# A change to a kernel

A Trainium2 kernel in raw Bass. Each change is traced through the code before it is run; then its result is given, and at the end why.

## The inputs

From the reference program:

~~~python
kernel_name = 'mk_gnn_resnorm_d1_gnn_r32_35d9a3'
~~~

The reference program's inputs, by name, type and shape:

~~~text
x: float32 [3125, 128]
src: int32 [53125]
dst: int32 [53125]
edge_attr_64: float32 [53125, 64]
L0_gnn_W1: float32 [320, 128]
L0_gnn_b1: float32 [128]
L0_gnn_W2: float32 [128, 128]
L0_gnn_b2: float32 [128]
L0_gnn_Wg: float32 [256, 128]
L0_gnn_bg: float32 [128]
L0_gnn_Wt: float32 [256, 128]
L0_gnn_bt: float32 [128]
L0_gnn_gamma: float32 [128]
L0_gnn_beta: float32 [128]
~~~

## The kernel

This version passes the check below. Parts that the changes do not touch are left out, as marked.

~~~python
from contextlib import ExitStack
import numpy as np
import concourse.bass as bass
from concourse import mybir
ALU = mybir.AluOpType
ACT = mybir.ActivationFunctionType
AX = mybir.AxisListType
F32 = mybir.dt.float32
I32 = mybir.dt.int32
F32R = mybir.dt.float32r
BF16 = mybir.dt.bfloat16
U16 = mybir.dt.uint16
P = 128
D = 128
DE = 64
WIN = 64
EPS = 1e-5
NG = 4
GT = 4
TILES = NG * GT
LAG = 2
CLOSE = 3
BR = 128
HI, LO, SOME, EACH = 0, 32, 64, 96
PICKED = (1, 3)
PIECES = 3
SPAN = 5
# ... lines 28 to 32 left out
def gnn_kernel(nc, x, xT, src_pt, dst_pt, dst_flat, base_tab, open_tab, efT,
               W1, b1, W2T, b2, Wg, bg, Wt, bt, gamma, beta, out):
    N = out.shape[0]
    NP = x.shape[0]
    NB, NT, ITERS = shapes(N, dst_pt.shape[1] * P)
    FINAL = ITERS - 1
    assert NP == NB * P and D == P
    NBASE = base_tab.shape[1]
    ROWS_LAST = N - (NB - 1) * P
    SUMS = 2
    LAST = NB - 1
# ... lines 44 to 46 left out
    NQ = len(PICKED)
    PC = GT - 1
    HALF = NB // 2
    with ExitStack() as ctx:
        def sb(name, shape, dt=F32):
            return ctx.enter_context(nc.sbuf_tensor(name, shape, dt))
        def ps(name, shape):
            return ctx.enter_context(nc.psum_tensor(name, shape, F32))
        def sem(name):
            return ctx.enter_context(nc.semaphore(name))
# ... lines 57 to 60 left out
        x_all = sb("x_all", [P, NB, D])
# ... lines 62 to 70 left out
        vec_parts = sb("vec_parts", [1, PIECES, 4 * D], BF16)
# ... lines 72 to 80 left out
        ident = sb("ident", [P, P])
# ... lines 82 to 85 left out
        base_f = sb("base_f", [P, NBASE])
        base_col = sb("base_col", [P, NBASE])
        slack = sb("slack", [P, NBASE])
        rel = sb("rel", [P, NT])
        dst_f = sb("dst_f", [P, NT])
        red = sb("red", [P, 4])
        bad = sb("bad", [P, 4])
        flag = sb("flag", [1, 1], I32)
        aggcnt = sb("aggcnt", [P, 2, NP])
        pst = sb("pst", [P, 2, NB, D])
        idx = sb("idx", [P, NG, GT], I32)
        lhs = sb("lhs", [P, NG, GT * P])
# ... lines 98 to 103 stand in the diff
        onehot = sb("onehot", [P, NG, GT, WIN])
        h = sb("h", [P, NG, GT, D])
        parts = sb("parts", [P, PIECES, NB, D], BF16)
        rest = xT_all[:, :].rearrange("p (b f) -> p b f", f=D)
        node_ids = sb("node_ids", [P, NB, P], U16)
        node_p = sb("node_p", [P, 1])
        src_f = sb("src_f", [P, NQ, ITERS])
        src16 = sb("src16", [ITERS, NQ * P], U16)
        srcb = [sb(f"srcb{q}", [P, P], U16) for q in range(NQ)]
        pick = [sb(f"pick{q}", [P, NB, P], BF16) for q in range(NQ)]
        xT_blk = [sb(f"xT_blk{s}", [P, P]) for s in range(NS)]
        ablk = [sb(f"ablk{s}", [P, P]) for s in range(NS)]
# ... lines 116 to 146 left out
        pre = [ps(f"pre{j}", [P, GT * D]) for j in range(NG)]
        pagg = [ps(f"pagg{r}", [P, 512]) for r in range(SUMS)]
        pnx = ps("pnx", [P, 512])
        pna = ps("pna", [P, 512])
        pflag = pagg[1]
# ... lines 152 to 155 left out
        banks = pre + pagg[0:1]
        XCH = 4
        NCH = -(-NB // XCH)
# ... lines 159 to 190 left out
        src16_out = sem("src16_out")
        srcb_in = [sem(f"srcb_in{q}") for q in range(NQ)]
        part_ready = [sem(f"part_ready{k}") for k in range(PIECES)]
        rest_ready = sem("rest_ready")
        pick_ready = [sem(f"pick_ready{q}") for q in range(NQ)]
        turn_done = sem("turn_done")
        rowsT_ready = sem("rowsT_ready")
        away_ready = sem("away_ready")
        ohT_ready = sem("ohT_ready")
        cnt_half = sem("cnt_half")
        cnt_kept = sem("cnt_kept")
        vec_split = sem("vec_split")
        bias_in = sem("bias_in")
        cnt_ready = sem("cnt_ready")
        oh_ready = sem("oh_ready")
        pre_done = sem("pre_done")
        sum_done = sem("sum_done")
# ... lines 208 to 213 stand in the diff
        ablk_ready = sem("ablk_ready")
        node_x_mm = sem("node_x_mm")
        node_mm = sem("node_mm")
        xg_ready = sem("xg_ready")
        gt_ready = sem("gt_ready")
        th_ready = sem("th_ready")
        upd_ready = sem("upd_ready")
        chain = [sem(f"chain{s}") for s in range(NS)]
        cblk_ready = sem("cblk_ready")
        out_ready = sem("out_ready")
        out_done = sem("out_done")
        g_idx_half = sem("g_idx_half")
# ... lines 226 to 237 left out
        def first(b):
            return isinstance(b, int) and b == 0
        def in_turn(b):
            return (b, 0, b)
# ... lines 242 to 244 left out
        def near(i, j, d):
            up, jj = divmod(j + d, NG)
            ii = i + up if up else i
            if isinstance(ii, int) and not 0 <= ii < ITERS:
                return None
            return ii, jj
        def out_buffer(b):
            return oblk_end[b - (LAST + 1 - OWN)] if isinstance(b, int) and b > LAST - OWN else oblk
        def closed(i, back=0):
            b = i - (LAG + back)
            return None if isinstance(b, int) and b < 0 else b
        def run_iterations(eng, body, between={}):
# ... lines 257 to 260 left out
            with eng.Fori(LAG + 3, FINAL) as i:
                body(i)
            body(FINAL)
        def gathers(j):
            return GT - 1 if j in PICKED else GT
        def gathered(i, j):
            return 16 * GT + i * (16 * gathers(j))
        def load_edges(eng, i, j):
            e0 = (i * TILES + j * GT) * P
            eng.dma_start(dstb[DE:P, j, :],
                          dst_flat[0:1, bass.ds(e0, GT * P)].to_broadcast([WIN, GT * P])).then_inc(edges_in[j], 16)
            eng.dma_start(lhs[0:DE, j, :], efT[:, bass.ds(e0, GT * P)]).then_inc(edges_in[j], 16)
        def load_base(eng, i, j):
            return eng.value_load(base_i[0:1, bass.ds(i * NG + j, 1)], min_val=0, max_val=N)
        def out_store(eng, b):
            eng.wait_ge(out_ready, b + 1)
            if isinstance(b, int) and b == LAST:
# ... lines 278 to 280 left out
        def loop_blocks(eng, stage):
            stage(0)
            with eng.Fori(1, NB - 1) as b:
                stage(b)
            stage(NB - 1)
        @block.sync
        def _(sp):
            sp.dma_start(w1s[:, :], W1[0:D, :]).then_inc(w1s_in, 16)
            for c in range(NCH):
                lo, hi = c * XCH * P, min((c + 1) * XCH, NB) * P
                sp.dma_start(xT_all[:, lo:hi], xT[:, lo:hi]).then_inc(xT_in[c], 16)
            sp.dma_start(w1d[:, :], W1[D:2 * D, :]).then_inc(w1d_in, 16)
            sp.dma_start(b1_bc[:, :], b1.to_broadcast([P, D])).then_inc(b1_in, 16)
            sp.dma_start(win[0:DE, :, :], W1[2 * D:2 * D + DE, :].rearrange("k (a n) -> k a n", a=1)
                         .to_broadcast([DE, NG, D])).then_inc(win_in, 16)
            for t, (table, ready, sent) in enumerate(((psrc_d, psrc_sb, psrc_out), (pdst_d, pdst_sb, pdst_out))):
                for c0, c1 in STORES:
                    lo, hi = c0 * XCH, min(c1 * XCH, NB)
                    sp.wait_ge(ready, c1)
                    sp.dma_start(table.rearrange("(b p) f -> p b f", p=P)[:, lo:hi, :],
                                 pst[:, t, lo:hi, :]).then_inc(sent, 16)
            sp.wait_ge(src16_ready, 1)
            sp.dma_start(src16_d, src16[:, :]).then_inc(src16_out, 16)
            def load_sources(i, j):
                q = PICKED.index(j)
                if not (isinstance(i, int) and i == 1):
                    take_waits(sp)
                    sp.wait_ge(pick_ready[q], i - 1)
                sp.dma_start(srcb[q][:, :],
                             src16_d[bass.ds(i, 1), q * P:(q + 1) * P].to_broadcast([P, P])).then_inc(srcb_in[q], 16)
            def block_load(b, s=0):
                if not first(b) and s == 0:
                    sp.wait_ge(node_x_mm, b)
                sent = blk_in[s]
                sp.dma_start(xT_blk[s][:, :], xT[:, bass.ds(b * P, P)]).then_inc(sent, 16)
                sp.dma_start(x_all[:, bass.ds(b, 1), :].rearrange("p a f -> p (a f)"),
                             x[bass.ds(b * P, P), :]).then_inc(sent, 16)
            def body(i):
                for j in range(NG):
                    if not first(i):
                        sp.wait_ge(pre_done, i * NG + (j - NG + 1))
                    if not first(i) and j + 1 in PICKED:
                        load_sources(i, j + 1)
                    base = load_base(sp, i, j)
                    if not first(i):
                        load_edges(sp, i, j)
                    if first(i) and j == 0:
                        sp.wait_ge(pdst_out, 16 * len(STORES))
                    sp.dma_start(win[DE:P, j, :], pdst_d[bass.ds(base, WIN), :]).then_inc(window_in[j], 16)
                    if j == 1 and closed(i, 1) is not None:
                        block_load(closed(i, 1))
            sp.wait_ge(win_in, 16)
            sp.wait_ge(src16_out, 16)
            sp.wait_ge(flag_ready, 1)
            bad_v = sp.value_load(flag[0:1, 0:1], min_val=0, max_val=3 * P)
            with sp.If(bad_v == 0):
                run_iterations(sp, body)
                block_load(LAST - 1)
                block_load(LAST, LAST_S)
                for b in range(LAST - 3, LAST + 1):
                    out_store(sp, b)
            with sp.Else():
                def load_tile(t):
                    if not isinstance(t, int):
                        sp.wait_ge(g_pre, t)
                    sp.dma_start(sef[:, :], efT[:, bass.ds(t * P, P)]).then_inc(g_ef, 16)
                load_tile(0)
                with sp.Fori(1, NT) as t:
                    load_tile(t)
                loop_blocks(sp, block_load)
            sp.wait_ge(out_done, 16 * NB)
        @block.gpsimd
        def _(pool):
            nc.gpsimd.iota(iota_i[:, :], pattern=[[1, P]], base=0, channel_multiplier=0).then_inc(iota_ready, 1)
            nc.gpsimd.iota(node_i[:, :], pattern=[[0, 1]], base=WIN, channel_multiplier=-1).then_inc(iota_ready, 1)
            pool.wait_ge(src_in, 16)
            for j in range(NG):
                for c in range(GT):
                    nc.gpsimd.indirect_dma_start(
                        out=gath[:, j, c, :], out_offset=None, in_=x,
                        in_offset=bass.IndirectOffsetOnAxis(ap=src_i[:, j * GT + c:j * GT + c + 1], axis=0)
# ... lines 362 to 364 left out
            def body(i):
                if first(i):
                    return
                for j in range(NG):
                    if isinstance(i, int) and i == 1:
# ... lines 370 to 382 left out
            with pool.Else():
                pool.wait_ge(pdst_out, 16 * len(STORES))
                def gather_tile(t):
                    pool.wait_ge(g_idx, t + 1)
                    if not isinstance(t, int):
# ... lines 388 to 397 left out
        def _(act):
# ... lines 399 to 405 left out
            nc.scalar.activation(idx[:, :, :], src_i[:, TILES:2 * TILES].rearrange("p (j c) -> p j c", c=GT),
                                 ACT.Copy).then_inc(idx_ready, 1)
            for j in range(NG):
                load_edges(act, 0, j)
            nc.scalar.activation(aggcnt[:, 0, :].rearrange("p (b f) -> p b f", f=P),
                                 ones[:, :].rearrange("p (a f) -> p a f", a=1).to_broadcast([P, NB, P]),
                                 ACT.Copy, scale=0.0).then_inc(zero_ready, 1)
# ... lines 413 to 420 left out
            def halve():
                act.wait_ge(wgt_in, 16 * 8)
                for w in (wx[:, 0:D], wa[:, 0:D], vec[0:1, 2 * D:3 * D]):
                    nc.scalar.activation(w, w, ACT.Copy, scale=0.5).then_inc(half, 1)
            def keep_fold():
                act.wait_ge(fold_mm, 1)
                nc.scalar.activation(w2a[:, :], pfold[:, 0:2 * D], ACT.Copy).then_inc(fold_ready, 1)
                nc.scalar.activation(vec[0:1, 0:2 * D], pfold[0:1, 2 * D:4 * D], ACT.Copy).then_inc(fold_ready, 1)
            def place_bias():
                act.wait_ge(vec_split, 4)
                act.wait_ge(vec_zero, 2)
                for row, lo in ((SOME, 0), (EACH, 2 * D)):
                    act.dma_start(biasw[row:row + PIECES, 0:2 * D],
                                  vec_parts[0:1, :, lo:lo + 2 * D]).then_inc(bias_in, 16)
            act.wait_ge(flag_ready, 1)
            bad_v = act.value_load(flag[0:1, 0:1], min_val=0, max_val=3 * P)
            def stage_copy(b, s, m):
                if not first(m):
                    act.wait_ge(node_mm, b)
                nc.scalar.activation(ablk[s][:, :], aggcnt[:, 0, bass.ds(b * P, P)], ACT.Copy).then_inc(ablk_ready, 1)
            def stage_xg(b, s, m):
                act.wait_ge(node_x_mm, b + 1)
                if not first(m):
                    act.wait_ge(gt_ready, b)
                nc.scalar.activation(xg[s][:, :], px[s][:, 0:2 * D], ACT.Copy).then_inc(xg_ready, 1)
            def stage_tanh(b, s, m):
                act.wait_ge(gt_ready, b + 1)
                if not first(m):
                    act.wait_ge(upd_ready, b)
                nc.scalar.activation(th[s][:, :], gt[s][:, :], ACT.Tanh).then_inc(th_ready, 1)
            def onehot_T(i, j):
                act.wait_ge(edges_in[j], i * 32 + 32)
                nc.scalar.activation(lhs[DE:P, j, :], dstb[DE:P, j, :], ACT.Abs,
                                     bias=base_col[DE:P, bass.ds(i * NG + j, 1)]).then_inc(away_ready, 1)
                act.wait_ge(away_ready, i * NG + (j + 1))
                nc.scalar.activation(lhs[DE:P, j, :], lhs[DE:P, j, :], ACT.Relu, bias=1.0,
                                     scale=-1.0, accum_out=cnt_win[DE:P, j:j + 1]).then_inc(ohT_ready, 1)
            def next_idx(i, j):
# ... lines 459 to 464 stand in the diff
                else:
                    act.wait_ge(sum_done, i * NG + (j + 1 - NG))
                    act.wait_ge(agg_done, i * NG + (j + 1 - NG))
                nc.scalar.activation(h[:, j, :, :], pre[j][:, :].rearrange("p (c f) -> p c f", f=D),
                                     ACT.Silu).then_inc(h_ready, 1)
                act.wait_ge(ohT_ready, i * NG + (j + 1))
                nc.scalar.activation(cnt_use[DE:P, j, 0:1], cnt_win[DE:P, j:j + 1], ACT.Copy).then_inc(cnt_half, 1)
                act.wait_ge(cnt_half, i * NG + (j + 1))
                nc.scalar.activation(cnt_use[DE:P, j, 1:2], cnt_use[DE:P, j, 0:1], ACT.Identity,
                                     bias=cnt_win[DE:P, j:j + 1], scale=-1.0).then_inc(cnt_kept, 1)
            def body(i):
# ... lines 476 to 481 stand in the diff
                        stage_xg(*in_turn(closed(i)))
# ... lines 483 to 495 stand in the diff
                        stage_tanh(*in_turn(closed(i, 1)))
                    if j == 1 and closed(i, 3) is not None:
                        out_store(act, closed(i, 3))
                    if isinstance(i, int) and i == 2 and j == 1:
                        place_bias()
            with act.If(bad_v == 0):
                act.wait_ge(psrc_sb, NCH)
                nc.scalar.activation(parts[:, 0, :, :], pst[:, 0, :, :], ACT.Copy).then_inc(part_ready[0], 1)
                for j in range(NG):
                    onehot_T(0, j)
                load_weights()
                act.wait_ge(rest_ready, 1)
# ... lines 508 to 513 stand in the diff
                stage_tanh(*ENDING)
            with act.Else():
                load_weights()
                halve()
                keep_fold()
                place_bias()
                def idx_tile(t):
                    if not isinstance(t, int):
                        act.wait_ge(g_gath, 32 * t)
                    nc.scalar.activation(sidx[:, 0:1], src_i[:, bass.ds(t, 1)], ACT.Copy).then_inc(g_idx_half, 1)
                    nc.scalar.activation(sidx[:, 1:2], dst_i[:, bass.ds(t, 1)], ACT.Copy).then_inc(g_idx, 1)
                    act.wait_ge(g_sum, t + 1)
                    if not isinstance(t, int):
                        act.wait_ge(g_mm, t * NB)
# ... lines 528 to 531 left out
                act.wait_ge(g_added, NT * NB)
                def stage(b):
                    stage_copy(*in_turn(b))
                    stage_xg(*in_turn(b))
                    stage_tanh(*in_turn(b))
# ... lines 537 to 539 left out
        def _(pe):
            n = 0
            for w, w_in in ((w1s, w1s_in), (w1d, w1d_in)):
                pe.wait_ge(w_in, 16)
                for c in range(NCH):
                    lo, hi = c * XCH, min((c + 1) * XCH, NB)
                    if w is w1s:
# ... lines 547 to 550 left out
                    for b in range(lo, hi):
                        mm = nc.tensor.matmul(banks[n % len(banks)][:, (b - lo) * D:(b - lo + 1) * D],
                                              lhsT=xT_all[:, b * P:(b + 1) * P], rhs=w[:, :], start=True, stop=True)
                    mm.then_inc(tab_mm, 1)
                    n += 1
                if w is w1s:
# ... lines 557 to 559 left out
                    for q in range(NQ):
                        nc.tensor.matmul(pflag[0:ITERS, (1 + q) * P:(2 + q) * P], lhsT=src_f[:, q, :], rhs=ident[:, :],
# ... lines 562 to 571 left out
            def node_x(b, s, m):
                pe.wait_ge(blk_in[s], m * 32 + 32)
                if not first(m):
                    pe.wait_ge(gt_ready, b)
                nc.tensor.matmul(px[s][:, 0:2 * D], lhsT=xT_blk[s][:, :], rhs=wx[:, :], start=True, stop=False)
            def node_bias(b, s, m):
                if isinstance(b, int):
# ... lines 579 to 583 left out
            def node_agg(b, s, m):
                if isinstance(b, int):
                    pe.wait_ge(fold_ready, 2)
                pe.wait_ge(ablk_ready, b + 1)
                if not first(m):
                    pe.wait_ge(gt_ready, b)
                nc.tensor.matmul(pa[s][:, 0:2 * D], lhsT=ablk[s][:, :], rhs=w2a[:, :],
                                 start=True, stop=True).then_inc(node_mm, 1)
            def pre_products(i, j):
                pe.wait_ge(window_in[j], i * 16 + 16)
                pe.wait_ge(ohT_ready, i * NG + (j + 1))
                if not first(i):
                    pe.wait_ge(h_ready, i * NG + (j + 1 - NG))
# ... lines 597 to 610 stand in the diff
                        mm = nc.tensor.matmul(pre[j][:, PC * D:(PC + 1) * D], lhsT=pick[PICKED.index(j)][:, b, :],
                                              rhs=parts[:, k, b, :], start=False,
                                              stop=(b == NB - 1 and k == PIECES - 1))
                return mm
            def turn_rows(j):
                pe.wait_ge(gath_in[j], 16 * GT)
                if j >= len(turned):
                    pe.wait_ge(rowsT_ready, j + 1 - len(turned))
                for c in range(GT):
                    mm = nc.tensor.matmul(turned[j % len(turned)][:, c * P:(c + 1) * P], lhsT=gath[:, j, c, :],
                                          rhs=ident[:, :], start=True, stop=True)
                mm.then_inc(turn_done, 1)
            def first_rows(j):
                pe.wait_ge(rowsT_ready, j + 1)
                for c in range(GT):
                    nc.tensor.matmul(pre[j][:, c * D:(c + 1) * D], lhsT=h[:, j, c, :], rhs=w1s[:, :],
                                     start=(c == 0), stop=False)
            def first_products(j):
                pe.wait_ge(window_in[j], 16)
                pe.wait_ge(ohT_ready, j + 1)
                for c in range(GT):
                    mm = nc.tensor.matmul(pre[j][:, c * D:(c + 1) * D], lhsT=lhs[:, j, c * P:(c + 1) * P],
                                          rhs=win[:, j, :], start=False, stop=(c == GT - 1))
                mm.then_inc(pre_done, 1)
            def agg_products(i, j):
                pe.wait_ge(oh_ready, i * NG + (j + 1))
                pe.wait_ge(h_ready, i * NG + (j + 1))
# ... lines 638 to 666 stand in the diff
                        pe.wait_ge(pdst_sb, NCH)
                    if j > 0:
                        first_rows(j - 1)
                first_rows(NG - 1)
                for j in range(NG):
                    first_products(j)
                run_iterations(pe, body, {1: fold})
# ... lines 674 to 679 stand in the diff
                pe.wait_ge(pdst_sb, NCH)
                fold()
                def sum_tile(t):
                    pe.wait_ge(g_ef, t * 16 + 16)
                    if not isinstance(t, int):
                        pe.wait_ge(g_sum, t)
                    nc.tensor.matmul(pre[0][:, 0:D], lhsT=sef[:, :], rhs=win[0:DE, 0, :],
                                     start=True, stop=True).then_inc(g_pre, 1)
                    pe.wait_ge(g_h, t + 1)
                    take_waits(pe)
                    with pe.Fori(0, NB) as b:
                        pe.wait_ge(g_oh, t * NB + b + 1)
                        nc.tensor.matmul(pagg[0][:, 0:P], lhsT=sh[:, :], rhs=soh[:, :], start=True, stop=True)
                        nc.tensor.matmul(pagg[0][:, P:2 * P], lhsT=ones[:, :], rhs=soh[:, :],
# ... lines 694 to 697 left out
                def stage(b):
                    node_x(*in_turn(b))
                    node_bias(*in_turn(b))
                    node_agg(*in_turn(b))
                loop_blocks(pe, stage)
        @block.vector
        def _(dve):
# ... lines 705 to 711 left out
            nc.vector.tensor_copy(node_f[:, :], node_i[:, :]).then_inc(prep, 1)
            done(3)
            nc.vector.tensor_scalar(node_p[:, :], node_f[:, :], -1.0, float(WIN), ALU.mult, ALU.add).then_inc(prep, 1)
            nc.vector.tensor_scalar(ident[:, :], iota_f[:, :], node_f[:, 0:1], float(WIN), ALU.add,
                                    ALU.is_equal).then_inc(prep, 1)
            dve.wait_ge(src_in, 16)
            for q in range(NQ):
                nc.vector.tensor_copy(src_f[:, q, :], src_i[:, :].rearrange("p (i t) -> p i t", t=TILES)
                                      [:, :, PICKED[q] * GT + PC]).then_inc(srcf_ready, 1)
            done(4)
            nc.vector.tensor_scalar(node_ids[:, :, :], iota_f[:, 0:NB].rearrange("p (b a) -> p b a", a=1)
                                    .to_broadcast([P, NB, P]), float(P), node_p[:, 0:1], ALU.mult,
# ... lines 724 to 729 stand in the diff
            done(10)
            for row in (HI, LO):
                nc.vector.memset(biasw[row:row + 1, 2 * D:2 * D + 1], 1.0).then_inc(vec_zero, 1)
            for s in range(NS):
                nc.vector.memset(cblk[s][EACH:EACH + PIECES, :], 1.0).then_inc(prep, 1)
            dve.wait_ge(tab_in, 48)
            nc.vector.tensor_copy(base_f[:, :], base_i[:, :]).then_inc(prep, 1)
            nc.vector.tensor_copy(dst_f[:, :], dst_i[:, :]).then_inc(prep, 1)
            done(14)
            nc.vector.tensor_scalar(base_col[:, :], base_f[:, :], -1.0, node_f[:, 0:1], ALU.mult,
                                    ALU.add).then_inc(prep, 1)
            nc.vector.tensor_tensor(slack[:, :], base_f[:, :], open_i[:, :], ALU.subtract).then_inc(prep, 1)
            nc.vector.tensor_tensor(rel[:, :].rearrange("p (g t) -> p g t", t=GT),
                                    dst_f[:, :].rearrange("p (g t) -> p g t", t=GT),
                                    base_f[:, :].rearrange("p (g a) -> p g a", a=1).to_broadcast([P, NBASE, GT]),
# ... lines 745 to 750 left out
            nc.vector.tensor_scalar(bad[:, 0:1], red[:, 0:1], float(WIN), None, ALU.is_ge).then_inc(prep, 1)
            nc.vector.tensor_scalar(bad[:, 1:3], red[:, 1:3], 0.0, None, ALU.is_lt).then_inc(prep, 1)
            done(22)
            nc.vector.tensor_reduce(bad[:, 3:4], bad[:, 0:3], AX.X, ALU.add).then_inc(bad_ready, 1)
            for n in range(2 * NCH):
# ... lines 756 to 760 left out
                lo, hi = n % NCH * XCH, min((n % NCH + 1) * XCH, NB)
                bk = banks[n % len(banks)][:, 0:(hi - lo) * D].rearrange("p (b f) -> p b f", f=D)
                dve.wait_ge(tab_mm, n + 1)
                if n < NCH:
                    nc.vector.tensor_copy(pst[:, 0, lo:hi, :], bk).then_inc(psrc_sb, 1)
                else:
                    b1v = b1_bc[:, :].rearrange("p (a f) -> p a f", a=1).to_broadcast([P, hi - lo, D])
                    nc.vector.tensor_tensor(pst[:, 1, lo:hi, :], bk, b1v, ALU.add).then_inc(pdst_sb, 1)
# ... lines 769 to 775 left out
            CHAIN = AT_MOM2 + 2
# ... lines 777 to 780 left out
            def count_rows(b, s, m):
                if not first(m):
                    dve.wait_ge(node_x_mm, b)
                blk = bass.ds(b * P, P)
                nc.vector.tensor_scalar(cblk[s][HI:LO + 1, :], aggcnt[HI:LO + 1, 1, blk], 1.0, None,
                                        ALU.max).then_inc(cnt_ready, 1)
                nc.vector.tensor_scalar(cblk[s][SOME:SOME + PIECES, :], aggcnt[SOME:SOME + PIECES, 1, blk], 0.0, None,
                                        ALU.is_gt).then_inc(cnt_ready, 1)
                dve.wait_ge(cnt_ready, b * 2 + 2)
                nc.vector.scalar_tensor_tensor(out=cblk[s][LO:LO + 1, :], in0=aggcnt[LO:LO + 1, 1, blk], scalar=1.0,
                                               in1=cblk[s][LO:LO + 1, :], op0=ALU.max,
                                               op1=ALU.subtract).then_inc(cblk_ready, 1)
# ... lines 793 to 803 left out
            def gate_sum(b, s, m, per=CHAIN):
# ... lines 805 to 808 left out
                if not first(m):
                    dve.wait_ge(th_ready, b)
                nc.vector.scalar_tensor_tensor(out=gt[s][:, :], in0=pa[s][:, 0:2 * D], scalar=rcp[s][:, :],
                                               in1=xg[s][:, :], op0=ALU.mult, op1=ALU.add).then_inc(gt_ready, 1)
            def mix_in(b, s, m, per=CHAIN):
                dve.wait_ge(th_ready, b + 1)
                dve.wait_ge(blk_in[s], m * 32 + 32)
                if isinstance(b, int):
                    dve.wait_ge(bc_in, 32)
                xv = x_all[:, bass.ds(b, 1), :].rearrange("p a f -> p (a f)")
                nc.vector.tensor_tensor(diff[s][:, :], xv, th[s][:, D:2 * D], ALU.subtract).then_inc(chain[s], 1)
                nc.vector.tensor_tensor(xb[s][:, :], xv, beta_bc[:, :], ALU.add).then_inc(chain[s], 1)
                after(s, m, 2, per)
                nc.vector.scalar_tensor_tensor(out=mix[s][:, :], in0=th[s][:, 0:D], scalar=1.0, in1=diff[s][:, :],
                                               op0=ALU.add, op1=ALU.mult).then_inc(chain[s], 1)
                after(s, m, AT_MOM1, per)
                nc.vector.scalar_tensor_tensor(out=upd[s][:, :], in0=mix[s][:, :], scalar=0.5,
                                               in1=th[s][:, D:2 * D], op0=ALU.mult, op1=ALU.add).then_inc(upd_ready, 1)
                dve.wait_ge(upd_ready, b + 1)
                nc.vector.bn_stats(stats[s][:, :], upd[s][:, :]).then_inc(chain[s], 1)
                after(s, m, AT_MOM1 + 1, per)
                if not isinstance(b, int):
                    take_waits(dve)
                nc.vector.bn_aggr(mvs[:, 0, :], stats[s][:, :]).then_inc(chain[s], 1)
            def rsqrt_pair(s, m, per=CHAIN):
                after(s, m, AT_RSTD, per)
                nc.vector.tensor_scalar(nhv[:, :], mvs[:, :, 1], EPS, -0.5, ALU.add, ALU.mult).then_inc(chain[s], 1)
                after(s, m, AT_RSTD + 1, per)
                nc.vector.tensor_scalar(yi[:, :], nhv[:, :].bitcast(I32), -0.5, MAGIC,
                                        ALU.mult, ALU.add).then_inc(chain[s], 1)
                for step in range(NEWTON):
# ... lines 840 to 845 left out
                    nc.vector.scalar_tensor_tensor(out=rstd[:, :], in0=yst[:, :], scalar=1.5, in1=y,
                                                   op0=ALU.add, op1=ALU.mult).then_inc(chain[s], 1)
            def norm_in(b, s, m, per=CHAIN):
# ... lines 849 to 852 left out
                nc.vector.scalar_tensor_tensor(out=ysum[s][:, :], in0=scaled[s][:, :], scalar=rstd[:, 0:1],
                                               in1=xb[s][:, :], op0=ALU.mult, op1=ALU.add).then_inc(chain[s], 1)
            def moments_out(b, s, m, mv, per=CHAIN):
# ... lines 856 to 858 left out
                if not isinstance(b, int):
                    take_waits(dve)
                nc.vector.bn_aggr(mv, stats[s][:, :]).then_inc(chain[s], 1)
            def norm_out(b, s, mv, y):
                if out_buffer(b) is oblk and not first(b):
# ... lines 864 to 866 left out
            def norm_one(b, s, m, per):
                after(s, m, CHAIN, per)
                nc.vector.tensor_scalar(nhv_one[:, :], mv_one[:, 1:2], EPS, -0.5, ALU.add, ALU.mult).then_inc(chain[s], 1)
                after(s, m, CHAIN + 1, per)
                nc.vector.tensor_scalar(yi_one[:, :], nhv_one[:, :].bitcast(I32), -0.5, MAGIC,
                                        ALU.mult, ALU.add).then_inc(chain[s], 1)
                for step in range(NEWTON):
# ... lines 874 to 876 left out
                                                   op0=ALU.mult, op1=ALU.mult).then_inc(chain[s], 1)
                    after(s, m, CHAIN + 3 + 2 * step, per)
                    nc.vector.scalar_tensor_tensor(out=rstd_one[:, :], in0=yst_one[:, :], scalar=1.5, in1=y,
                                                   op0=ALU.add, op1=ALU.mult).then_inc(chain[s], 1)
                after(s, m, CHAIN_ONE, per)
                norm_out(b, s, mv_one[:, 0:1], rstd_one[:, :])
            def prepare(i, j):
                if not first(i):
                    dve.wait_ge(agg_done, i * NG + (j + 1 - NG))
                i0 = iota_f[:, 0:WIN].rearrange("p (a w) -> p a w", a=1).to_broadcast([P, GT, WIN])
                r0 = (rel[:, bass.ds(i * TILES + j * GT, GT)].rearrange("p (k a) -> p k a", a=1)
                      .to_broadcast([P, GT, WIN]))
                nc.vector.tensor_tensor(onehot[:, j, :, :], i0, r0, ALU.is_equal).then_inc(oh_ready, 1)
            def add_rows(i, j):
                dve.wait_ge(pre_done, i * NG + (j + 1))
# ... lines 892 to 912 stand in the diff
                if not first(b):
                    after(0, b, AT_APPLY, CHAIN)
                    norm_out(b - 1, 0, mvs[:, 1, 0:1], rstd[:, 1:2])
                norm_in(b, 0, b)
            def body(i):
                for j in range(NG):
                    if isinstance(i, int) and i == FINAL and j == CLOSE:
                        return
                    if not first(i):
                        add_rows(i, j)
                    back = near(i, j, -1)
                    if back:
# ... lines 925 to 949 stand in the diff
                count_rows(*in_turn(LAST - 1))
                moments_out(*in_turn(LAST - 2), mvs[:, 1, :])
                add_rows(FINAL, NG - 1)
                base = load_base(dve, FINAL, NG - 1)
                gate_sum(*in_turn(LAST - 1))
                mix_in(*in_turn(LAST - 1))
                add_window(FINAL, NG - 1, base)
                dve.wait_ge(added, ITERS * NG)
                count_rows(*ENDING)
                rsqrt_pair(0, LAST - 1)
                gate_sum(*ENDING)
                after(0, LAST - 1, AT_APPLY, CHAIN)
                norm_out(LAST - 2, 0, mvs[:, 1, 0:1], rstd[:, 1:2])
                norm_in(*in_turn(LAST - 1))
                moments_out(*in_turn(LAST - 1), mvs[:, 1, :])
                mix_in(*ENDING)
# ... lines 966 to 972 left out
            with dve.If(bad_v == 0):
                prepare(0, 0)
                for j in range(NG):
# ... lines 976 to 978 left out
                    if j == 1:
                        dve.wait_ge(part_ready[0], 1)
# ... lines 981 to 986 left out
            with dve.Else():
                def sum_tile(t):
                    dve.wait_ge(g_pre, t + 1)
                    dve.wait_ge(g_gath, t * 32 + 32)
                    if not isinstance(t, int):
                        dve.wait_ge(g_h, t)
                    nc.vector.tensor_tensor(pre[1][:, 0:D], pre[0][:, 0:D], sgath[:, 0, :], ALU.add).then_inc(g_sum0, 1)
                    dve.wait_ge(g_sum0, t + 1)
                    nc.vector.tensor_tensor(pre[1][:, 0:D], pre[1][:, 0:D], sgath[:, 1, :], ALU.add).then_inc(g_sum, 1)
                    if not isinstance(t, int):
                        dve.wait_ge(g_oh, t * NB)
                    nc.vector.tensor_copy(shift[:, :], dst_f[:, bass.ds(t, 1)]).then_inc(g_shift, 1)
                    with dve.Fori(0, NB) as b:
                        dve.wait_ge(g_shift, t * (NB + 1) + b + 1)
                        nc.vector.tensor_scalar(soh[:, :], iota_f[:, :], shift[:, 0:1], None,
                                                ALU.is_equal).then_inc(g_oh, 1)
                        dve.wait_ge(g_oh, t * NB + b + 1)
                        nc.vector.tensor_scalar(shift[:, :], shift[:, :], float(P), None,
                                                ALU.subtract).then_inc(g_shift, 1)
                        dve.wait_ge(g_mm, t * NB + b + 1)
                        w = aggcnt[:, 0:2, bass.ds(b * P, P)]
                        nc.vector.tensor_tensor(w, w, pagg[0][:, 0:2 * P].rearrange("p (a w) -> p a w", a=2),
                                                ALU.add).then_inc(g_added, 1)
                    dve.wait_ge(g_added, t * NB + NB)
# ... lines 1011 to 1015 left out
                def stage(b):
                    count_rows(*in_turn(b))
                    gate_sum(*in_turn(b), CHAIN_ONE)
                    mix_in(*in_turn(b), CHAIN_ONE)
                    rsqrt_pair(0, b, CHAIN_ONE)
                    norm_in(*in_turn(b), CHAIN_ONE)
                    moments_out(*in_turn(b), mv_one[:, :], CHAIN_ONE)
                    norm_one(*in_turn(b), CHAIN_ONE)
                loop_blocks(dve, stage)
def kernel(x, src, dst, edge_attr_64, L0_gnn_W1, L0_gnn_b1, L0_gnn_W2, L0_gnn_b2, L0_gnn_Wg, L0_gnn_bg,
# ... lines 1026 to 1035 left out
    opened = np.array([[P * max(i - LAG + (j >= CLOSE), 0) for j in range(NG)] for i in range(iters)], np.int32)
    arrays = {
        "x": x_p, "xT": x_p.T, "src_pt": src_p.reshape(-1, P).T, "dst_pt": dst_p.reshape(nt, P).T,
        "dst_flat": dst_p.reshape(1, -1), "base_tab": dst_p[::GT * P].reshape(1, -1),
# ... lines 1040 to 1052 left out
~~~

## The check

Each version is built for the chip and then run in the instruction-level simulator with its race detector on. The run must end, and the outputs must be finite and agree with the reference within bounds. A version can fail by a data race, a semaphore race, a deadlock, NaN or inf, wrong values, a read of memory that it has not written, or a refusal by the build. The simulator fills memory that was never written with NaN and refuses most reads of bytes that still belong to an earlier tile. The race detector takes semaphore waits and drains, with what follows from them, as order. Queue order serves between TensorE's matmuls and transposes, except in the row-tile case below; on another engine it does not order a compute instruction's write after an earlier compute instruction's read, whatever the distance. It also counts as data races, when nothing orders them, two engines on one PSUM bank and 32-partition quadrant, reads included; two matmuls from different row tiles of one tiling mode into one bank and quadrant; and two Pool instructions in which different Q7 cores both read or both write the same 16 partitions, the cores being counted from each operand's start partition. A wait on an engine's compute instruction covers its earlier compute instructions. Most reads of SBUF or PSUM bytes last written under another tensor's name are refused, padding included.

## Change 1, to the kernel above

~~~diff
--- before.py
+++ after.py
@@ -98,6 +98,8 @@
         cnt_win = sb("cnt_win", [P, NG])
         cnt_use = sb("cnt_use", [P, NG, 2], BF16)
         ident16 = sb("ident16", [P, P], BF16)
+        pair = sb("pair", [P, WIN])
+        sums = [sb(f"sums{r}", [P, D]) for r in range(SUMS)]
         dstb = sb("dstb", [P, NG, GT * P], I32)
         win = sb("win", [P, NG, D])
         gath = sb("gath", [P, NG, GT, D])
@@ -208,6 +210,9 @@
         h_ready = sem("h_ready")
         zero_ready = sem("zero_ready")
         agg_done = sem("agg_done")
+        sums_kept = sem("sums_kept")
+        pair_ready = sem("pair_ready")
+        shift_done = sem("shift_done")
         added = sem("added")
         passed = sem("passed")
         blk_in = [sem(f"blk_in{s}") for s in range(NS)]
@@ -459,6 +464,11 @@
                 act.wait_ge(gath_in[j], gathered(i, j))
                 nc.scalar.activation(idx[:, j, :], src_i[:, bass.ds(i * TILES + (TILES + j * GT), GT)],
                                      ACT.Copy).then_inc(idx_ready, 1)
+            def keep_sums(i, j):
+                act.wait_ge(agg_done, i * NG + (j + 1))
+                if not (first(i) and j < SUMS):
+                    act.wait_ge(shift_done, i * NG + (j + 1 - SUMS))
+                nc.scalar.activation(sums[j % SUMS][:, :], pagg[j % SUMS][:, 0:D], ACT.Copy).then_inc(sums_kept, 1)
             def silu(i, j):
                 if first(i):
                     act.wait_ge(pre_done, j + 1)
@@ -476,6 +486,8 @@
                 for j in range(NG):
                     if not (isinstance(i, int) and (i in (0, FINAL) or i == 1 and j == 0)):
                         next_idx(i, j)
+                    if near(i, j, -1):
+                        keep_sums(*near(i, j, -1))
                     if isinstance(i, int) and i == FINAL and j == CLOSE:
                         act.wait_ge(added, i * NG + CLOSE)
                         stage_copy(*in_turn(closed(i)))
@@ -483,13 +495,13 @@
                         silu(i, j)
                         break
                     silu(i, j)
-                    if j == CLOSE and closed(i) is not None:
-                        act.wait_ge(added, i * NG + CLOSE)
-                        stage_copy(*in_turn(closed(i)))
                     if first(i) and j == NG - 1:
                         next_idx(1, 0)
                     if near(i, j, 3) and not first(near(i, j, 3)[0]):
                         onehot_T(*near(i, j, 3))
+                    if j == CLOSE and closed(i) is not None:
+                        act.wait_ge(added, i * NG + CLOSE)
+                        stage_copy(*in_turn(closed(i)))
                     if j == 3 and closed(i) is not None:
                         stage_xg(*in_turn(closed(i)))
                     if j == 0 and closed(i, 1) is not None:
@@ -508,6 +520,7 @@
                 nc.scalar.activation(parts[:, 1, :, :], rest, ACT.Copy).then_inc(part_ready[1], 1)
                 run_iterations(act, body, {1: halve, 2: keep_fold})
                 stage_tanh(*in_turn(LAST - 1))
+                keep_sums(FINAL, NG - 1)
                 act.wait_ge(added, ITERS * NG)
                 stage_copy(*ENDING)
                 stage_xg(*ENDING)
@@ -597,14 +610,14 @@
                 for c in range(GT):
                     mm = nc.tensor.matmul(pre[j][:, c * D:(c + 1) * D], lhsT=lhs[:, j, c * P:(c + 1) * P],
                                           rhs=win[:, j, :], start=True, stop=not (c == PC and j in PICKED))
-                if j in PICKED:
-                    if isinstance(i, int) and i == 1:
-                        for k in range(PIECES):
-                            pe.wait_ge(part_ready[k], 1)
-                    pe.wait_ge(pick_ready[PICKED.index(j)], i)
-                    picked_rows(j, 0, HALF)
-                else:
+                if not (j in PICKED):
                     mm.then_inc(pre_done, 1)
+            def open_picks(i, j):
+                if isinstance(i, int) and i == 1:
+                    for k in range(PIECES):
+                        pe.wait_ge(part_ready[k], 1)
+                pe.wait_ge(pick_ready[PICKED.index(j)], i)
+                picked_rows(j, 0, HALF)
             def picked_rows(j, lo, hi):
                 for b in range(lo, hi):
                     for k in range(PIECES):
@@ -638,29 +651,39 @@
                 if not (first(i) and j < SUMS):
                     pe.wait_ge(added, i * NG + (j + 1 - SUMS))
                 for c in range(GT):
-                    nc.tensor.matmul(pagg[j % SUMS][:, 0:WIN], lhsT=h[:, j, c, :], rhs=onehot[:, j, c, :],
-                                     start=(c == 0), stop=(c == GT - 1))
+                    half_of = (c % 2) * WIN
+                    nc.tensor.matmul(pagg[j % SUMS][half_of:half_of + WIN, 0:D], lhsT=onehot[:, j, c, :],
+                                     rhs=h[:, j, c, :], start=(c < 2), stop=(c >= 2))
                 pe.wait_ge(cnt_kept, i * NG + (j + 1))
                 for k in range(2):
-                    mm = nc.tensor.matmul(pagg[j % SUMS][:, WIN:2 * WIN],
+                    mm = nc.tensor.matmul(pagg[j % SUMS][:, D + WIN:D + 2 * WIN],
                                           lhsT=cnt_use[DE:P, j, k:k + 1].to_broadcast([WIN, P]),
                                           rhs=ident16[DE:P, DE:P], start=(k == 0), stop=(k == 1))
                 mm.then_inc(agg_done, 1)
+            def shift_sums(i, j):
+                pe.wait_ge(sums_kept, i * NG + (j + 1))
+                nc.tensor.matmul(pagg[j % SUMS][:, D:D + WIN], lhsT=sums[j % SUMS][:, :], rhs=pair[:, :],
+                                 start=True, stop=True).then_inc(shift_done, 1)
             def body(i):
                 for j in range(NG):
                     if near(i, j, -1):
                         agg_products(*near(i, j, -1))
                     if j == 0 and closed(i, 1) is not None:
                         node_agg(*in_turn(closed(i, 1)))
+                    if near(i, j, 2) and not first(near(i, j, 2)[0]):
+                        pre_products(*near(i, j, 2))
+                    if near(i, j, -1):
+                        shift_sums(*near(i, j, -1))
                     if near(i, j, 1) and (j + 1) % NG in PICKED and not first(near(i, j, 1)[0]):
                         picked_rows((j + 1) % NG, HALF, NB).then_inc(pre_done, 1)
-                    if near(i, j, 2) and not first(near(i, j, 2)[0]):
-                        pre_products(*near(i, j, 2))
+                    if near(i, j, 2) and (j + 2) % NG in PICKED and not first(near(i, j, 2)[0]):
+                        open_picks(*near(i, j, 2))
                     if j == 3 and closed(i) is not None:
                         node_x(*in_turn(closed(i)))
                         node_bias(*in_turn(closed(i)))
             with pe.If(bad_v == 0):
                 pe.wait_ge(prep, PREP)
+                pe.wait_ge(pair_ready, 1)
                 for j in range(NG):
                     turn_rows(j)
                     if j == 1:
@@ -674,6 +697,7 @@
                 node_x(*ENDING)
                 node_agg(*in_turn(LAST - 1))
                 agg_products(FINAL, NG - 1)
+                shift_sums(FINAL, NG - 1)
                 node_bias(*ENDING)
                 node_agg(*ENDING)
             with pe.Else():
@@ -724,6 +748,7 @@
                                     ALU.add).then_inc(prep, 1)
             done(5)
             nc.vector.tensor_copy(ident16[:, :], ident[:, :]).then_inc(prep, 1)
+            nc.vector.tensor_tensor(pair[:, :], ident[:, 0:WIN], ident[:, WIN:P], ALU.add).then_inc(pair_ready, 1)
             nc.vector.memset(biasw[:, :], 0.0).then_inc(prep, 1)
             for s in range(NS):
                 nc.vector.memset(cblk[s][:, :], 0.0).then_inc(prep, 1)
@@ -892,21 +917,22 @@
                 dve.wait_ge(gath_in[j], gathered(i, j))
                 z = pre[j][:, 0:gathers(j) * D].rearrange("p (c f) -> p c f", f=D)
                 nc.vector.tensor_tensor(z, z, gath[:, j, 0:gathers(j), :], ALU.add).then_inc(sum_done, 1)
-            def pick_sources(i, j):
+            def pick_sources(i, j, lo, hi):
                 q = PICKED.index(j)
                 dve.wait_ge(srcb_in[q], i * 16)
-                for b0 in range(0, NB, SPAN):
+                for b0 in range(lo, hi, SPAN):
                     pk = nc.vector.tensor_tensor(pick[q][:, b0:b0 + SPAN, :],
                                                  srcb[q][:, :].rearrange("p (a e) -> p a e", a=1)
                                                  .to_broadcast([P, SPAN, P]), node_ids[:, b0:b0 + SPAN, :],
                                                  ALU.is_equal)
-                pk.then_inc(pick_ready[q], 1)
+                if hi == NB:
+                    pk.then_inc(pick_ready[q], 1)
             def add_window(i, j, base):
-                dve.wait_ge(agg_done, i * NG + (j + 1))
+                dve.wait_ge(shift_done, i * NG + (j + 1))
                 if not (first(i) and j == 0):
                     dve.wait_ge(added, i * NG + j)
                 w = aggcnt[:, :, bass.ds(base, WIN)]
-                nc.vector.tensor_tensor(w, w, pagg[j % SUMS][:, 0:2 * WIN]
+                nc.vector.tensor_tensor(w, w, pagg[j % SUMS][:, D:D + 2 * WIN]
                                         .rearrange("p (a w) -> p a w", w=WIN), ALU.add).then_inc(added, 1)
             def norm_pair(b):
                 rsqrt_pair(0, b)
@@ -925,25 +951,28 @@
                         base = load_base(dve, *back)
                     if near(i, j, 1):
                         prepare(*near(i, j, 1))
-                    if back:
-                        add_window(*back, base)
                     if first(i) and j == 0:
                         dve.wait_ge(part_ready[1], 1)
                         nc.vector.tensor_tensor(parts[:, 2, :, :], rest, parts[:, 1, :, :],
                                                 ALU.subtract).then_inc(part_ready[2], 1)
-                    if j == CLOSE and closed(i) is not None:
-                        dve.wait_ge(added, i * NG + CLOSE)
-                        count_rows(*in_turn(closed(i)))
-                    if j in PICKED and near(i, j, NG):
-                        pick_sources(*near(i, j, NG))
                     if j == 0 and closed(i, 1) is not None:
                         gate_sum(*in_turn(closed(i, 1)))
-                    if j == 1 and closed(i, 1) is not None:
-                        mix_in(*in_turn(closed(i, 1)))
                     if j == 2 and closed(i, 1) is not None:
                         norm_pair(closed(i, 1))
                     if j == 3 and closed(i, 1) is not None:
                         moments_out(*in_turn(closed(i, 1)), mvs[:, 1, :])
+                    picks = j in PICKED and near(i, j, NG)
+                    if picks:
+                        pick_sources(*near(i, j, NG), 0, 2 * SPAN)
+                    if back:
+                        add_window(*back, base)
+                    if j == CLOSE and closed(i) is not None:
+                        dve.wait_ge(added, i * NG + CLOSE)
+                        count_rows(*in_turn(closed(i)))
+                    if picks:
+                        pick_sources(*near(i, j, NG), 2 * SPAN, NB)
+                    if j == 1 and closed(i, 1) is not None:
+                        mix_in(*in_turn(closed(i, 1)))
             def close_last():
                 add_window(FINAL, CLOSE - 1, load_base(dve, FINAL, CLOSE - 1))
                 dve.wait_ge(added, FINAL * NG + CLOSE)
~~~

### Trace

1. The hunks in order.
- New SBUF: `pair` [128,64], `sums0`/`sums1` [128,128]; 256+1024 bytes per partition.
- New semaphores `sums_kept`, `pair_ready`, `shift_done`.
- ACT: `keep_sums` copies `pagg[j % 2][:, 0:D]` to `sums`; called for the previous group, and once after the loop.
- ACT: `stage_copy` moves behind `onehot_T`.
- PE: the first half of the picks leaves `pre_products` for `open_picks`.
- PE: `agg_products` swaps operands; counts move to columns 192:256; `shift_sums` writes 128:192.
- PE body: `pre_products` now stands ahead of the second `picked_rows`; `shift_sums` lies between them; `open_picks` comes last.
- PE waits `pair_ready`; a tail `shift_sums` is added.
- DVE: builds `pair`; `pick_sources` is split by `lo, hi`; `add_window` waits `shift_done` and reads columns 128:256; the body is reordered.

2. Do the new products compute the old sums? `onehot[:, j, c, :]` as lhsT has K=128, M=64, with rhs `h` N=128. c=0 and c=2 write partitions 0:64, c=1 and c=3 write 64:128. `start=(c < 2)` clears quadrants 0-1 at c=0 and 2-3 at c=1, so c=2,3 accumulate on their own halves. The Trainium skill's PSUM page puts the cleared region at bank × written quadrants, which keeps the halves apart. `pair[p,w]` is 1 where p is w or w+64, so `sums.T @ pair` is [feature, window] with the halves added. The values are right.

3. Do the later starts spoil data in the bank? The count group's k=0 start clears bits after the sum group has ended; k=1 adds at 192:256. The shift start clears bits only and overwrites 128:192. The data of the counts remains. `add_window` reads 128:256 as two groups of 64, sums then counts. Both fit the 512 columns.

4. Who orders `pagg`, `sums` and `pair`? PE `agg_done`, then ACT `keep_sums` (waits `i * NG + (j + 1)`), then PE `shift_sums` waits `sums_kept` at the same count, then DVE waits `shift_done`, and the next use of the bank waits `added` at `j + 1 - SUMS`. For group 2 of trip 0, `keep_sums` waits `shift_done >= 1`, the previous reader of `sums0`. `pair` reads `ident` after `done(5)`, and both its inputs start at partition 0. PE waits `pair_ready` before any shift. All are closed by these waits.

5. Can the new chain deadlock? At PE (0,1): agg(0,0), then shift(0,0), needing `sums_kept` 1, which ACT issues at (0,1) before silu(0,1). agg(0,0) needs h of group 0, already made at ACT (0,0). At PE (0,3), `pre_products(1,1)` needs onehot_T(1,1), issued by ACT at (0,2), ahead of keep(0,2). `open_picks(1,1)` needs `pick_ready[0] >= 1`; DVE issues those picks at (0,1), after add_window(0,0), which needs shift(0,0), earlier on PE. At the end, ACT (FINAL,3) issues keep(FINAL,2) before `added >= 4*FINAL + 3`; the tail keep(FINAL,3) precedes PE's tail shift. No cycle appears.

6. The split of `pick_sources`: blocks 0:10, then 10:NB, with the increment only where `hi == NB`. The wait on `srcb_in` is repeated at the same count. PE waits the full increment before either half of the products, and DVE's later increment covers its earlier writes. Closed.

7. Do the increments of `pre_done` still come in group order? The old body at j=0 ran `picked_rows(1, HALF, NB).then_inc(pre_done, 1)` and then `pre_products(i,2)` with its increment. The new body has `pre_products(*near(i, j, 2))` first, and group 2 is not picked, so `if not (j in PICKED): mm.then_inc(pre_done, 1)` fires first.
By hand:
- Preamble: four `first_products` give 4.
- PE (0,2): `pre_products(1,0)` gives 5; group (0,3) is first and has no second half.
- PE (0,3): `pre_products(1,1)` makes no increment; `open_picks(1,1)` writes the first half of the picks into `pre[1]` columns 384:512.
- PE (1,0): agg(0,3); `pre_products(1,2)` gives **6**; shift(0,3); `picked_rows(1, HALF, NB)` gives 7.

8. Who relies on 6? DVE (1,1) runs `add_rows(1,1)`, which waits `pre_done >= 1*4 + 2 = 6` and then `gath_in[1]`, and it reads and writes `pre[1][:, 0:384]`. The 6 now comes from group 2's products, issued before the second half of the picks of group 1. The open matmuls write `pre[1]` columns 384:512, all quadrants, same bank.
Does some other wait close this? DVE (1,0) waits `shift_done >= 4` in add_window(0,3); that shift is issued before `picked_rows`, so it covers none of it. `gath_in[1]` is a DMA matter that does not depend on `picked_rows`. `pick_ready` goes from DVE to PE. agg(1,0) comes later on PE, and its `agg_done` is awaited by ACT at (1,1) and by DVE's add_window only after `add_rows(1,1)`. Nothing orders the two.

9. What follows on ACT? `silu(1,1)` waits `sum_done` and reads all of `pre[1]`, columns 384:512 included. keep(1,0) on ACT, just before it, waits `agg_done >= 5`, whose matmuls come after `picked_rows` on PE, so ACT's read is ordered. The DVE access in step 8 has no such cover: disjoint columns, but one bank and the same quadrants. The PSUM page counts that as a collision, whichever columns are touched.

10. Does it recur? At PE (1,2), `pre_products(2,0)` increments to 8 before `picked_rows(3, ...)` gives 9, while `add_rows(1,3)` waits 8. The same hole opens in `pre[3]` on each trip. Every increment is on PE in order, so each wait is met by a determined instruction, only the wrong one; that is no semaphore race.

11. Weighing: sums, counts, shift chain and slot reuse hold. The swapped order of `pre_done` leaves DVE's `add_rows` on a picked group unordered against PE's matmuls into the same bank from trip 1 on. The first failure expected is a data race by PSUM bank conflict on `pre1`.

Verdict before the run: it fails with a data race (chance of passing: 4 in 100).

### Result

The version failed with a data race.

~~~text
PsumBankConflict: PSUM bank conflict (core 0): DVE READ(pre1) and the earlier PE WRITE(pre1) both use PSUM bank 1, partitions 0-31, and nothing orders them: the earlier instruction is PE instruction #205 and engine DVE is only synchronized with PE instructions through #179.
Prior Instruction I-2222 :  PE Matmult out=[dt.float32@pre1_set+384:[[512, 128], [1, 128]]] in=[dt.bfloat16@parts_set+5760:[[9600, 128], [1, 128]], dt.bfloat16@pick0_set+2560:[[3200, 128], [1, 128]]] start_tensor_calc=False stop_tensor_calc=False tile_size=(128, 128) tile_position=(0, 0) 
Current Instruction I-3914 : DVE TensorTensor wait:S[gath_in1]>=112 out=[dt.float32@pre1_set:[[512, 128], [1, 384]]] in=[dt.float32@pre1_set:[[512, 128], [1, 384]], dt.float32@gath_set+512:[[2048, 128], [1, 384]]] op=AluOpType.add  update:S[sum_done]++1
~~~

## Trying a fix

Steps 7 and 8 already found this. DVE I-3914 is `add_rows(1, 1)` with `gath_in1 >= 112`; PE I-2222, #205, is a `picked_rows` matmul at `pre1` column 384. DVE is synchronized only through #179. The group's increment is again to precede the next group's, also for step 10's `pre[3]`.

~~~diff
--- before.py
+++ after.py
@@ -671,10 +671,10 @@
                     if j == 0 and closed(i, 1) is not None:
                         node_agg(*in_turn(closed(i, 1)))
+                    if near(i, j, 1) and (j + 1) % NG in PICKED and not first(near(i, j, 1)[0]):
+                        picked_rows((j + 1) % NG, HALF, NB).then_inc(pre_done, 1)
                     if near(i, j, 2) and not first(near(i, j, 2)[0]):
                         pre_products(*near(i, j, 2))
                     if near(i, j, -1):
                         shift_sums(*near(i, j, -1))
-                    if near(i, j, 1) and (j + 1) % NG in PICKED and not first(near(i, j, 1)[0]):
-                        picked_rows((j + 1) % NG, HALF, NB).then_inc(pre_done, 1)
                     if near(i, j, 2) and (j + 2) % NG in PICKED and not first(near(i, j, 2)[0]):
                         open_picks(*near(i, j, 2))
~~~

At PE (1,0) `picked_rows` now gives 6 and `pre_products(1,2)` gives 7, so each `add_rows` waits for its own group; the later rewrite of `pick` is covered too. The picks had their wait in the previous `open_picks`, so moving them adds no wait, and `pre_products` still precedes `shift_sums`. The remaining risk is a second fault in the reordered DVE or ACT bodies, partly in left-out lines, that this race hid. It looks small. Chance of passing: 86 in 100.

The patched version passed the check.

The run confirms the cure: on PE, each picked group's last matmul again precedes the next group's increment of `pre_done`. It does not test a chip, as the patched version was not run on one. No wait was added. Given up is one part of the change, the place of the second half of the picks behind `pre_products` and `shift_sums`; the shift chain, `open_picks` and the split `pick_sources` stay.

## Why change 1 failed

`dve.wait_ge(pre_done, i * NG + (j + 1))` names a position in a count that all groups share. It guards a bank only while PE increments in group order. Before the change, `picked_rows` stood ahead of `pre_products` and kept that order. The rule that disjoint columns of one bank and quadrant still collide stands in the check and on the Trainium skill's PSUM page.

A chip can be harmed. The PSUM page says overlapping accesses raise `PSUM_COLLISION`, corrupt reads and drop most VectorE writes. Whether they overlap here is not run.

The trace in hindsight. The forecast before the first run was right, by the real cause. Steps 7 and 8 decided it and hold in the count 5, 6, 7 and the wait for 6.

False steps:
- Step 5, "DVE issues those picks at (0,1), after add_window(0,0)": blocks 0:10 are issued before `add_window`; only 10:25 and the increment follow.
- Step 8, "its `agg_done` is awaited by ACT at (1,1) and by DVE's add_window": `add_window` now waits `shift_done`.
- Step 10, "in `pre[3]` on each trip": trip 0 runs no picks into `pre[3]`, and in FINAL `near(FINAL, 2, 2)` is None, so `picked_rows(3, ...)` itself gives 4·FINAL + 4, the awaited value.

None alters the finding. The patched version's pass supports the shift chain and the split picks in the simulator. Step 4's cover of `ident` by `done(5)` rests on left-out lines: neither `done` nor the first `prep` increments are printed.

To carry over. When a change swaps two blocks on one engine that increment the same semaphore, recount which instruction supplies each awaited value. Do so especially where a wait uses a group's position in a shared count to guard a PSUM bank.
